# A change to a kernel

A Trainium2 kernel in raw Bass. Each change is traced through the code before it is run; then its result is given, and at the end why.

## The inputs

From the reference program:

~~~python
kernel_name = 'mk_hybrid_d2_jaxref_r8_c7c349'
~~~

The reference program's inputs, by name, type and shape:

~~~text
L0_attn_a_x: float32 [2, 1024, 256]
L0_attn_a_lora_start_indices: int32 [4]
L0_attn_a_Wq: float32 [256, 256]
L0_attn_a_Aq: float32 [4, 16, 256]
L0_attn_a_Bq: float32 [4, 256, 16]
L0_attn_a_Wk: float32 [256, 256]
L0_attn_a_Ak: float32 [4, 16, 256]
L0_attn_a_Bk: float32 [4, 256, 16]
L0_attn_a_Wv: float32 [256, 256]
L0_attn_a_Av: float32 [4, 16, 256]
L0_attn_a_Bv: float32 [4, 256, 16]
L0_attn_a_Wo: float32 [256, 256]
L0_attn_a_Ao: float32 [4, 16, 256]
L0_attn_a_Bo: float32 [4, 256, 16]
L0_attn_b_Wq: float32 [256, 256]
L0_attn_b_Wk: float32 [256, 256]
L0_attn_b_Wv: float32 [256, 256]
L0_attn_b_Wf: float32 [32, 256]
L0_attn_b_bf: float32 [32]
L0_attn_b_Wo: float32 [256, 256]
L0_ffn_lut: float32 [16]
L0_ffn_gate_idx: int32 [688, 256]
L0_ffn_up_idx: int32 [688, 256]
L0_ffn_down_idx: int32 [256, 688]
L1_attn_a_W_qkv: float32 [256, 768]
L1_attn_a_b_qkv: float32 [768]
L1_attn_a_W_out: float32 [256, 256]
L1_attn_a_b_out: float32 [256]
L1_attn_b_gamma: float32 [256]
L1_attn_b_beta: float32 [256]
L1_attn_b_W_in: float32 [256, 384]
L1_attn_b_b_in: float32 [384]
L1_attn_b_W_out: float32 [128, 256]
L1_attn_b_b_out: float32 [256]
L1_attn_b_W_skip: float32 [256, 256]
L1_attn_b_b_skip: float32 [256]
L1_ffn_W_fc: float32 [1024, 256]
L1_ffn_W_proj: float32 [256, 1024]
~~~

## The kernel

This version passes the check below. Parts that the changes do not touch are left out, as marked.

~~~python
from contextlib import ExitStack
import numpy as np
import concourse.bass as bass
from concourse import mybir
F32 = mybir.dt.float32
F32R = mybir.dt.float32r
BF16 = mybir.dt.bfloat16
I32 = mybir.dt.int32
ACT = mybir.ActivationFunctionType
ALU = mybir.AluOpType
AX = mybir.AxisListType.X
P = 128
BATCH, SEQ, DIM = 2, 1024, 256
TILES = SEQ // P
KD = DIM // P
CHUNK = 512
CHUNKS = SEQ // CHUNK
EPS = 1e-5
N_LORA, RANK = 4, 16
LR = N_LORA * RANK
LUT = 16
INTER = 688
IT = -(-INTER // P)
NL = KD * 2 * INTER + IT * DIM
HIDDEN = 1024
HT = HIDDEN // P
GROUP = 64
SCAN = 128
GH = 4
SLOTS = 4
PAIRS = [(0, 0), (0, 1), (0, 2), (1, 0), (1, 1), (2, 0)]
NP = len(PAIRS)
RUNS = [(0, 3), (3, 2), (5, 1)]
WHOLE, HALF_ROWS = 128, 64
# ... lines 35 to 40 stand in the diff
class Phase:
    def __init__(self, nc, old):
        self.nc, self.old, self.ctx, self.mine = nc, old, ExitStack(), []
    def sem(self, name):
        s = self.ctx.enter_context(self.nc.semaphore(name))
        self.mine.append(s)
        return s
    def __enter__(self):
        self.ctx.__enter__()
        return self
    def block(self):
        b = self.ctx.enter_context(self.nc.Block())
        return b
    def clear_old(self, eng):
        for s in self.old:
            eng.sem_clear(s)
        self.old.clear()
    def __exit__(self, *a):
        self.ctx.__exit__(*a)
        self.old.extend(self.mine)
def build(nc, io, out, upto=99):
    old = []
    with ExitStack() as ctx:
        def sb(name, shape, dt=F32):
            return ctx.enter_context(nc.sbuf_tensor(name, shape, dt))
        x = sb("x", [P, TILES, DIM])
        xn = sb("xn", [P, 3, DIM])
        un = sb("un", [P, 3, DIM])
        stats = sb("stats", [P, 2, TILES, 6])
        mv = sb("mv", [P, 2, TILES, 2])
        var = sb("var", [P, 2, TILES])
        sd = sb("sd", [P, 2, TILES])
        rstd = sb("rstd", [P, 2, TILES])
        rms = sb("rms", [P, 3, TILES])
        xnT = sb("xnT", [P, KD, SEQ])
        attn_tok = sb("attn_tok", [P, TILES, DIM])
# ... lines 77 to 85 stand in the diff
        wA = sb("wA", [P, 4, KD, DIM])
        wB = sb("wB", [P, 4, KD, DIM])
        wC = sb("wC", [P, 4, KD, DIM])
        wf = sb("wf", [P, KD, 32])
        bf = sb("bf", [P, 1])
        nbf = sb("nbf", [P, 1])
        carry = sb("carry", [P, P])
        bqk = sb("bqk", [P, 2, KD])
        bv = sb("bv", [P, DIM])
        bo = sb("bo", [P, DIM])
        wL_hi = sb("wL_hi", [P, NL], F32R)
        w1T = sb("w1T", [P, KD, HIDDEN], F32R)
        w2T = sb("w2T", [P, HT, DIM], F32R)
        win = sb("win", [P, KD, 3 * SCAN])
        wout = sb("wout", [P, DIM])
        wskip = sb("wskip", [P, KD, DIM])
        bin_ = sb("bin", [P, 3])
        gb = sb("gb", [P, 2, KD])
        bos = sb("bos", [P, 2, DIM])
        cs = sb("cs", [P, 2, SEQ])
        rot = sb("rot", [P, P])
        idf = sb("idf", [P, P])
        idb = sb("idb", [P, P], BF16)
        minus_idb = sb("minus_idb", [P, P], BF16)
# ... lines 110 to 116 left out
        ps = ctx.enter_context(nc.psum_tensor("ps", [P, 8, CHUNK], F32))
        with ExitStack() as part:
            psb_ = lambda name, shape, dt=F32: part.enter_context(nc.sbuf_tensor(name, shape, dt))
            arena_q, arena_k, probs = psb_("arena_q", [P, 8192]), psb_("arena_k", [P, 8192]), psb_("probs", [P, 4, 2, CHUNK])
        with ExitStack() as part:
            psb_ = lambda name, shape, dt=F32R: part.enter_context(nc.sbuf_tensor(name, shape, dt))
# ... lines 123 to 128 left out
        with ExitStack() as part:
            psb_ = lambda name, shape, dt=F32R: part.enter_context(nc.sbuf_tensor(name, shape, dt))
# ... lines 131 to 134 left out
        with ExitStack() as part:
            psb_ = lambda name, shape, dt=F32R: part.enter_context(nc.sbuf_tensor(name, shape, dt))
            x_hi, x_lo = psb_("x_hi", [P, KD, SEQ]), psb_("x_lo", [P, KD, SEQ])
            h_hi, h_lo = psb_("h_hi", [P, HT, SEQ]), psb_("h_lo", [P, HT, SEQ])
        with ExitStack() as part:
            psb_ = lambda name, shape, dt=F32: part.enter_context(nc.sbuf_tensor(name, shape, dt))
# ... lines 141 to 144 left out
        def psb(bank, rows, cols):
            return ps[0:rows, bank, :].bitcast(BF16)[:, 0:cols]
        parts_d = nc.dram_tensor("parts_scratch", [2, KD, CHUNKS, 3, P, CHUNK], BF16, kind="Internal").ap()
        cparts_d = nc.dram_tensor("gates_scratch", [3, 32, SEQ], BF16, kind="Internal").ap()
        wlo_d = nc.dram_tensor("wlo_scratch", [P, NL], F32, kind="Internal").ap()
        def lora(ph, name, room, banks):
# ... lines 151 to 158 left out
            def dve_mask(dve):
                n_chain = [0]
                def settle(ins):
                    n_chain[0] += 1
                    ins.then_inc(chain, 1)
                    dve.wait_ge(chain, n_chain[0])
                dve.wait_ge(lora_ld, 32)
                settle(dve.tensor_scalar(pick_row[:, 0:4], starts[:], row_no[:, 0:1], None, ALU.is_le))
                settle(dve.tensor_reduce(pick_row[:, 4:5], pick_row[:, 0:4], AX, ALU.add))
                settle(dve.tensor_scalar(pick_row[:, 5:6], pick_row[:, 4:5], -1.0, 0.0, ALU.add, ALU.max))
                settle(dve.tensor_tensor(pick_row[:, 6:7], pick_row[:, 5:6], adapter[:], ALU.is_equal))
                settle(dve.tensor_scalar(row_no[:], row_no[:], 1.0, None, ALU.add))
                dve.tensor_scalar(la, la, pick_row[:, 6:7], None, ALU.mult).then_inc(masked, 1)
# ... lines 172 to 189 left out
        def prologue():
            with Phase(nc, old) as ph:
# ... lines 192 to 261 left out
                def _(dve):
                    n_tern = [0]
                    def ternary(m, i):
# ... lines 265 to 273 left out
                        elif i == 1:
                            ins = dve.tensor_scalar(s_bf, s_sum, 1.0 / GROUP, 1e-8, ALU.mult, ALU.max)
                        elif i == 2:
                            ins = dve.tensor_copy(s_sc, s_bf)
                        elif i == 3:
                            ins = dve.tensor_scalar(s_t, s_sc, 257.0 / 512.0, None, ALU.mult)
                        elif i == 4:
                            ins = dve.tensor_tensor(three(pos), three(wraw[:, m, :]), bc(s_t), ALU.is_gt)
                        elif i == 5:
                            ins = dve.tensor_tensor(three(pos), three(pos), bc(s_sc), ALU.mult)
                        else:
                            dve.wait_ge(absd, 3 * m + 3)
                            ins = dve.tensor_tensor(wb[:, m, :], pos, neg[:, m * 2048 // 2:(m + 1) * 2048 // 2].bitcast(BF16), ALU.mult)
# ... lines 287 to 289 left out
                    dve.tensor_tensor(lut_lo[:], lutb[:], lut_hi[:].bitcast(F32), ALU.subtract).then_inc(lut_parts, 1)
# ... lines 291 to 299 left out
                    for r, (c0, n) in enumerate(rounds):
                        for v in range(LUT):
# ... lines 302 to 304 left out
                            dve.tensor_scalar(hits[:, q % 3, 0:n], idx[:, c0:c0 + n], float(v), None, ALU.is_equal).then_inc(hit_ready, 1)
# ... lines 306 to 319 left out
                    dve.tensor_scalar(nbf[:], bf[:], -1.0, None, ALU.mult)
                @block.scalar
                def _(act):
# ... lines 323 to 326 left out
                    def diagonals(q):
                        if q >= 4:
                            act.wait_ge(decoding, q - 3)
                        for part, lut in enumerate((lut_hi, lut_lo)):
                            a = act.activation(diag[:, q % 4, part, :], idf[:], ACT.Copy, scale=lut[:, q % LUT:q % LUT + 1].bitcast(F32))
# ... lines 332 to 375 left out
                def _(pe):
                    def turn_weights(m, j):
# ... lines 378 to 385 left out
                        for k in range(KD):
                            for i in range(2):
                                if m == 0:
                                    src = wb[:, 0, (2 * j + i) * DIM + k * P:(2 * j + i) * DIM + (k + 1) * P]
                                    at = (k * 2 + i) * P
                                else:
                                    src = wb[:, 1, k * HIDDEN + (2 * j + i) * P:k * HIDDEN + (2 * j + i + 1) * P]
                                    at = (i * 2 + k) * P
                                t = pe.transpose(psb(TR + q % 2, P, 1024)[:, at:at + P], src, idb[:])
                        t.then_inc(tr_ready, 1)
                    for r, (c0, n) in enumerate(rounds):
                        for v in range(LUT):
# ... lines 398 to 407 left out
                            for part in range(2):
                                for b in range(3):
                                    m = min(CHUNK, n - b * CHUNK)
                                    mm = pe.matmul(ps[:, 3 * part + b, 0:m], diag[:, q % 4, part, :], hits[:, q % 3, b * CHUNK:b * CHUNK + m],
# ... lines 412 to 417 left out
        def row_tiles(ph, name, kind, w=None, bias=(), norms=1, split=None, before=None, row=0, hidden=None):
# ... lines 419 to 450 left out
            def pe(pe, next_job=lambda pe, i: None, late=None):
# ... lines 452 to 477 left out
                def turn(t):
# ... lines 479 to 481 left out
                    for j, src in enumerate((xn, un)[0:norms]):
                        for k in range(KD):
                            at = (2 * j + k) * P
                            tr = pe.transpose(ps[:, 4 + t % 2, at:at + P], src[:, t % 3, k * P:(k + 1) * P], idf[:])
# ... lines 486 to 499 left out
            def dve(dve, next_job=lambda dve, i: None, late=None):
                n_chain = [0]
                def settle(ins):
                    n_chain[0] += 1
                    ins.then_inc(chain, 1)
                    dve.wait_ge(chain, n_chain[0])
                def residual(t):
# ... lines 507 to 512 left out
                    if kind == "tern":
                        hidden.wait_scale(dve, t)
                        dve.scalar_tensor_tensor(out=x[:, t, :], in0=po, scalar=rms[:, 2, t:t + 1], in1=x[:, t, :],
                                                 op0=ALU.mult, op1=ALU.add).then_inc(x_new, 1)
# ... lines 517 to 519 left out
                def measure(t, j):
                    settle(dve.bn_stats(stats[:, j, t, :], x[:, t, :] if j == 0 else xn[:, t % 3, :]))
                    settle(dve.bn_aggr(mv[:, j, t, :], stats[:, j, t, :]))
                    dve.tensor_scalar(var[:, j, t:t + 1], mv[:, j, t, 1:2], EPS, None, ALU.add).then_inc(var_ready[j], 1)
                def normalise(t, j):
                    dve.wait_ge(sd_ready[j], t + 1)
                    settle(dve.reciprocal(rstd[:, j, t:t + 1], sd[:, j, t:t + 1]))
# ... lines 527 to 529 left out
                    dve.tensor_scalar(dst[:, t % 3, :], src, mv[:, j, t, 0:1], rstd[:, j, t:t + 1],
                                      ALU.subtract, ALU.mult).then_inc(n_ready[j], 1)
                    if j < norms - 1:
                        dve.wait_ge(n_ready[j], t + 1)
                def keep_rest(t):
                    dve.wait_ge(kept, t + 1)
                    tok = slice(t * P, (t + 1) * P)
                    dve.tensor_tensor(split[1][:, :, tok], ps[:, 4 + t % 2, 0:DIM].rearrange("p (k n) -> p k n", k=KD),
                                      split[0][:, :, tok].bitcast(F32), ALU.subtract).then_inc(rest_kept, 1)
# ... lines 539 to 594 left out
        def lut_hidden(ph, name, before):
            wlo_loaded, gu_ready, silu_ready, h_ready, hi_ready, lo_ready = (
                ph.sem(f"{name}_{s}") for s in ("wlo_loaded", "gu_ready", "silu_ready", "h_ready", "hi_ready", "lo_ready"))
            jobs = [(i, c) for c in range(CHUNKS) for i in range(IT)]
            bank = lambda n: (6, 0, 2)[n % 3]
            def wait_tokens(pe, t):
                if t == 0:
                    pe.wait_ge(h_ready, len(jobs) - 1)
                if t % (TILES // CHUNKS) == 0:
                    pe.wait_ge(hi_ready, IT * (t // (TILES // CHUNKS) + 1))
                    pe.wait_ge(lo_ready, IT * (t // (TILES // CHUNKS) + 1))
            def sp(sp):
                sp.dma_start(wL_lo[:].bitcast(F32), wlo_d).then_inc(wlo_loaded, 16)
            def pe_job(pe, n):
                i, c = jobs[n]
                r, tok = min(P, INTER - i * P), slice(c * CHUNK, (c + 1) * CHUNK)
                if i == 0:
                    before.wait_turned(pe, (c + 1) * TILES // CHUNKS)
# ... lines 613 to 621 left out
                for g in range(2):
                    for at, (k, wp, xp) in enumerate(parts):
                        mm = pe.matmul(ps[0:r, bank(n) + g, :], gate_up(wp)[:, k, g * INTER + i * P:g * INTER + i * P + r],
                                       xp[:, k, tok], start=(at == 0), stop=(at == len(parts) - 1))
                mm.then_inc(gu_ready, 1)
            def act_job(act, n):
                if n < len(jobs):
# ... lines 629 to 633 left out
                    act.activation(h_ring[0:r, n % 4, :], ps[0:r, bank(n), :], ACT.Silu).then_inc(silu_ready, 1)
# ... lines 635 to 639 left out
            def dve_job(dve, n):
                if n < len(jobs):
                    r = min(P, INTER - jobs[n][0] * P)
                    dve.wait_ge(silu_ready, n + 1)
                    dve.tensor_tensor(h_ring[0:r, n % 4, :], ps[0:r, bank(n) + 1, :], h_ring[0:r, n % 4, :],
                                      ALU.mult).then_inc(h_ready, 1)
                if 1 <= n <= len(jobs):
# ... lines 647 to 650 left out
                    dve.tensor_tensor(lh_lo[0:r, i, tok], h_ring[0:r, (n - 1) % 4, :], lh_hi[0:r, i, tok].bitcast(F32),
                                      ALU.subtract).then_inc(lo_ready, 1)
# ... lines 653 to 655 left out
        def tern_hidden(ph, name, before):
# ... lines 657 to 659 left out
            jobs = [(m, c) for c in range(CHUNKS) for m in range(HT)]
            bank = lambda n: (2, 3, 6)[n % 3]
            r_ring, SUMS = u_sb, 7
            per = TILES // CHUNKS
            total = un[:].rearrange("p b n -> p (b n)")[:, 0:CHUNK]
            LAG = 4
            used = lambda n: (HT - 1) * jobs[n][1] + max(jobs[n][0], 1)
            def wait_tokens(pe, t):
                if t % per == 0:
                    pe.wait_ge(hi_ready, HT * (t // per + 1))
                    pe.wait_ge(lo_ready, HT * (t // per + 1))
            def wait_scale(dve, t):
                if t % per == 0:
                    dve.wait_ge(scale_ready, t // per + 1)
            def pe_job(pe, n):
                if n < len(jobs):
                    m, c = jobs[n]
                    if m == 0:
                        before.wait_turned(pe, (c + 1) * per)
# ... lines 679 to 683 left out
                    for i, (k, xp) in enumerate(parts):
                        mm = pe.matmul(ps[:, bank(n), :], w1T[:, k, m * P:(m + 1) * P], xp[:, k, c * CHUNK:(c + 1) * CHUNK],
                                       start=(i == 0), stop=(i == len(parts) - 1))
                    mm.then_inc(f_ready, 1)
                for c in range(CHUNKS):
                    if n == HT * (c + 1) + LAG - 1:
# ... lines 690 to 692 left out
                        for t in range(per):
                            mm = pe.matmul(ps[:, SUMS, c * per + t:c * per + t + 1], total[:, t * P:(t + 1) * P], onesf[:, 0:1],
                                           start=True, stop=True)
                        mm.then_inc(summed, 1)
            def act_job(act, n):
                if n < len(jobs):
# ... lines 699 to 702 left out
                    act.activation(r_ring[:, n % 2, :], ps[:, bank(n), :], ACT.Relu).then_inc(relu_ready, 1)
# ... lines 704 to 712 left out
                for c in range(CHUNKS):
                    if n == HT * (c + 1) + LAG - 1:
                        act.wait_ge(ms_ready, c + 1)
                        act.activation(rms[:, 1, c * per:(c + 1) * per], rms[:, 0, c * per:(c + 1) * per], ACT.Sqrt).then_inc(root_ready, 1)
            def dve_job(dve, n):
                if n < len(jobs):
                    dve.wait_ge(relu_ready, n + 1)
                    if n >= 4:
                        dve.wait_ge(added, used(n - 4))
                    dve.scalar_tensor_tensor(out=h_ring[:, n % 4, :], in0=ps[:, bank(n), :], scalar=0.0, in1=r_ring[:, n % 2, :],
                                             op0=ALU.max, op1=ALU.mult).then_inc(h_ready, 1)
                if 1 <= n <= len(jobs):
# ... lines 725 to 728 left out
                    dve.tensor_tensor(h_lo[:, m, tok], h_ring[:, (n - 1) % 4, :], h_hi[:, m, tok].bitcast(F32),
                                      ALU.subtract).then_inc(lo_ready, 1)
                for c in range(CHUNKS):
                    if n == HT * (c + 1) + LAG - 1:
                        of = slice(c * per, (c + 1) * per)
                        dve.wait_ge(summed, c + 1)
                        dve.tensor_scalar(rms[:, 0, of], ps[:, SUMS, of], 1.0 / HIDDEN, float(np.finfo(np.float32).eps),
                                          ALU.mult, ALU.add).then_inc(ms_ready, 1)
                        dve.wait_ge(root_ready, c + 1)
                        dve.reciprocal(rms[:, 2, of], rms[:, 1, of]).then_inc(scale_ready, 1)
            def pool(pool):
                for n, (m, c) in enumerate(jobs):
# ... lines 741 to 745 left out
                    if used(n) > 1:
                        pool.wait_ge(added, used(n) - 1)
# ... lines 748 to 753 left out
        def scan(ph, before):
# ... lines 755 to 758 left out
            def wait_tokens(pe, t):
                if t % (TILES // CHUNKS) == 0:
                    pe.wait_ge(y_ready, t // (TILES // CHUNKS) + 1)
            def pe_job(pe, n):
                c, e = n // 3, n % 3
                if e == 0:
                    before.wait_turned(pe, (c + 1) * TILES // CHUNKS)
# ... lines 766 to 773 left out
            def act(act):
                for c in range(CHUNKS):
# ... lines 776 to 780 left out
            def dve(dve):
                for c in range(CHUNKS):
                    tok = slice(c * CHUNK, (c + 1) * CHUNK)
                    dve.wait_ge(gate_done, 2 * c + 1)
                    dve.tensor_scalar(oma[:, tok], alpha[:, tok], -1.0, 1.0, ALU.mult, ALU.add).then_inc(one_minus, 1)
                    dve.wait_ge(g_ready, 3 * c + 2)
                    dve.scalar_tensor_tensor(out=ab[:, tok], in0=ps[:, banks[c][1], :], scalar=bin_[:, 1:2], in1=alpha[:, tok],
                                             op0=ALU.add, op1=ALU.mult).then_inc(ab_ready, 1)
                    dve.wait_ge(one_minus, c + 1)
                    dve.wait_ge(ab_ready, c + 1)
                    dve.tensor_tensor_scan(hs[:, tok], oma[:, tok], ab[:, tok],
                                           hs[:, c * CHUNK - 1:c * CHUNK] if c else 0.0, ALU.mult, ALU.add).then_inc(h_ready, 1)
                    dve.wait_ge(gate_done, 2 * c + 2)
                    dve.wait_ge(h_ready, c + 1)
                    dve.tensor_tensor(yT[:, tok], hs[:, tok], tc[:, tok], ALU.mult).then_inc(y_ready, 1)
            st = Stage()
            st.n, st.pe_job, st.act, st.dve, st.wait_tokens = 3 * CHUNKS, pe_job, act, dve, wait_tokens
# ... lines 798 to 800 left out
        def plan(rows, rope, bias):
            per_tile = GH * rows // P
            PASS1 = []
            for half in range(2):
                for t in range(4 * half, TILES):
                    n = min(P * (t + 1) - CHUNK * half, CHUNK)
                    per = min(CHUNK // n, per_tile)
                    for slot in range(0, per_tile, per):
                        for side in range(P // rows):
                            PASS1.append((half, n, side, slot, per, t, t // 4 == half))
            PASS2 = [(c, j) for c in range(CHUNKS) for j in range(4 * (c + 1))]
# ... lines 812 to 816 left out
            for b in range(len(PASS1)):
                due = (b + 1) / len(PASS1) - AHEAD
                ahead = 1 if due > 0 else 2
                EARLY += ahead == 2
                at = min(i for i, e in enumerate(ends) if e > due + ahead - 1 - 1e-9)
                DEAL[at // 4][at % 4].append((ahead, b))
            last = max(i for i in range(4 * len(PASS2)) if (1, len(PASS1) - 1) in DEAL[i // 4][i % 4])
            TURN_MAX = last + TURN_LAG
            JOBS = [(a, dt, c) for dt in range(KD) for c in range(CHUNKS) for a in range(2)]
            FIRST = len(JOBS) // KD
# ... lines 827 to 842 left out
            START = len(PASS1) + EARLY
            job_banks, early_banks = ((4, 5, 0, 1), (2, 3)) if rope else ((2, 3, 4, 5), (0, 1))
            def p1_bank(i):
                if i < FIRST_C:
                    return early_banks[i % 2]
                return (job_banks + early_banks)[(i - FIRST_C) % 6] if i < START else P1_RING[(i - START) % 3]
            def p1_before(i):
                if i >= START:
                    return max(i - 2, START)
                return max((j for j in range(max(0, i - 8), i) if p1_bank(j) == p1_bank(i)), default=-1) + 1
            pl = Plan()
            pl.rows, pl.per_tile, pl.masks = rows, per_tile, masks_whole if rows == WHOLE else masks_half
            pl.PASS1, pl.PASS2, pl.DEAL, pl.EARLY, pl.TURN_MAX = PASS1, PASS2, DEAL, EARLY, TURN_MAX
            pl.JOBS, pl.FIRST, pl.START, pl.p1_bank, pl.p1_before = JOBS, FIRST, START, p1_bank, p1_before
# ... lines 857 to 860 left out
        def attention(ph, name, d, w, before, ffn, scale=1.0, rope=False, bias=False, gates=False, rows=WHOLE):
            pl = plan(rows, rope, bias)
            sides, per_tile, masks = P // rows, pl.per_tile, pl.masks
            PASS1, PASS2, DEAL, EARLY, TURN_MAX = pl.PASS1, pl.PASS2, pl.DEAL, pl.EARLY, pl.TURN_MAX
            JOBS, FIRST, START, p1_bank, p1_before = pl.JOBS, pl.FIRST, pl.START, pl.p1_bank, pl.p1_before
            PE_JOBS, ACT_JOBS, FRONT, job_bank = pl.PE_JOBS, pl.ACT_JOBS, pl.FRONT, pl.job_bank
            used = SLOTS * per_tile * SEQ // 2
            mparts = mparts_sb[:].rearrange("p (s r n) -> p s r n", s=sides, r=3)
            aug_q, aug_k = (a[:, 0:used].bitcast(BF16).rearrange("p (s c h t) -> p s c h t", s=SLOTS, c=CHUNKS, h=per_tile)
                            for a in (arena_q, arena_k))
            heads = DIM // d
            groups = heads // GH
            LAST_RING = START + (groups - 1) * len(PASS1) - EARLY + (groups - 1) + 2 * (groups - 1) - 1
# ... lines 874 to 879 left out
            m_row = rows - 3 if gates else data
            gate_row = m_row - 3
            pad = gate_row - data
            rows1, rows2 = m_row, m_row + 3
# ... lines 884 to 894 left out
            first_loaded = [sem(f"first_loaded{c}") for c in range(CHUNKS)]
            loaded = [sem(f"loaded{s}") for s in range(SLOTS)]
            placed = [sem(f"placed{s}") for s in range(2)]
            filled, p1_ready, p1_free, mp_ready, turned, mT_ready = (
                sem(s) for s in ("filled", "p1_ready", "p1_free", "mp_ready", "turned", "mT_ready"))
            if sides == 1:
# ... lines 901 to 904 left out
            n_load = sides * 2 * len(RUNS) if sides > 1 else NP + len(RUNS)
            pieces = CHUNKS if sides > 1 else 1
            QK, V, ACC, MISC = 2, 6, 6, 7
# ... lines 908 to 914 left out
            lag = 2 if sides == 1 else 1
# ... lines 916 to 922 left out
            g_pt = arena_k[:, 8192 - 384:8192].bitcast(BF16).rearrange("p (r n) -> p r n", r=3)
            def sp(sp):
# ... lines 925 to 931 left out
                def load_chunk(g, c, landed):
                    s, dt, h0 = g % SLOTS, g * GH // in_tile, g * GH % in_tile
                    flat = lambda a: a.rearrange("p h t -> p (h t)")
                    for side in range(sides):
                        r0, at = side * rows, h0 + side * per_tile
                        src = lambda a: parts_d[a, dt, c].rearrange("r (e h) t -> r e h t", h=in_tile)[:, :, at:at + per_tile, :]
                        for part, (r, n) in enumerate(RUNS):
                            if sides > 1:
                                one = src(0)[part].rearrange("e h t -> e (h t)")
                                sp.dma_start(flat(aug_q[r0 + r * d:r0 + (r + n) * d, s, c, :, :]),
                                             one.unsqueeze(0).to_broadcast([n, d, per_tile * CHUNK])).then_inc(landed, 16)
                            else:
                                for copy in range(r, r + n):
                                    sp.dma_start(flat(aug_q[copy * d:(copy + 1) * d, s, c, :, :]),
                                                 src(0)[part].rearrange("e h t -> e (h t)")).then_inc(landed, 16)
                            sp.dma_start(flat(aug_k[r0 + r * d:r0 + (r + n) * d, s, c, :, :]),
                                         src(1)[0:n].rearrange("r e h t -> (r e) (h t)")).then_inc(landed, 16)
                def load(g):
                    s, dt, h0 = g % SLOTS, g * GH // in_tile, g * GH % in_tile
                    if g >= SLOTS:
                        sp.wait_ge(p2_ready, 2 * len(PASS2) * (g - SLOTS + 1))
                    if sides > 1:
                        for c in range(CHUNKS):
                            load_chunk(g, c, loaded[s])
                        return
                    flat = lambda a: a.rearrange("p c h t -> p c (h t)")
                    def src(a, r, n):
                        of = parts_d[a, dt].rearrange("c r (e h) t -> r e c h t", h=in_tile)[r:r + n, :, :, h0:h0 + GH, :]
                        return of.rearrange("r e c h t -> (r e) c (h t)")
                    for part, (r, n) in enumerate(RUNS):
                        for copy in range(r, r + n):
                            sp.dma_start(flat(aug_q[copy * d:(copy + 1) * d, s]), src(0, part, 1)).then_inc(loaded[s], 16)
                        sp.dma_start(flat(aug_k[r * d:(r + n) * d, s]), src(1, 0, n)).then_inc(loaded[s], 16)
                def fill_rows():
                    if ffn:
                        sp.wait_ge(before.po_ready, TILES)
# ... lines 968 to 974 stand in the diff
                def place(g):
                    sp.wait_ge(mT_ready, g + 1)
                    for side in range(sides):
                        of = 96 // sides
                        sp.dma_start(aug_q[m_row + side * rows:m_row + side * rows + 3, g % SLOTS],
                                     mT[of * side:of * side + of, g % 2, :]).then_inc(placed[g % 2], 16)
                def store_gates():
                    sp.wait_ge(gate_parts, 4)
                    for q in range(4):
                        sp.dma_start(cparts_d[:, :, 256 * q:256 * q + 256].rearrange("r p n -> p r n"),
                                     g_pt[32 * q:32 * q + 32]).then_inc(gstored, 16)
                def load_gates(g):
                    if g == 0:
                        sp.wait_ge(gstored, 64)
                        sp.wait_ge(filled, 16 * sides * 3)
                    for side in range(sides):
                        at = g * GH + side * per_tile
                        for c in range(CHUNKS):
                            sp.dma_start(aug_k[side * rows + gate_row:side * rows + gate_row + 3, g % SLOTS, c, :, :],
                                         cparts_d[:, at:at + per_tile, c * CHUNK:(c + 1) * CHUNK]).then_inc(gates_in[g % SLOTS], 16)
                fill_rows()
                for c in range(CHUNKS):
                    if c and gates:
# ... lines 998 to 1022 left out
            def pool(pool):
                pool.memset(vh[:, :, :, 0:1], 1.0).then_inc(ones, 1)
                pool.wait_ge(ones, 1)
                if rope:
                    for n, (a, dt, c) in enumerate(JOBS):
# ... lines 1028 to 1030 left out
                        pool.tensor_tensor(fcos[:, n % 2], f[:, n % 2], cs[:, 0, c * CHUNK:(c + 1) * CHUNK],
                                           ALU.mult).then_inc(cos_ready, 1)
                for step in range(groups * len(PASS2)) if sides == 1 else ():
# ... lines 1034 to 1041 left out
            def pe_project(pe, n):
                a, dt, c = JOBS[n]
                if n < 4:
                    before.wait_turned(pe, (c + 1) * TILES // CHUNKS)
# ... lines 1046 to 1049 left out
                bank = QK + n % 2 if rope else job_bank(n)
                for k in range(KD):
                    mm = pe.matmul(ps[:, bank, :], w[:, a, k, dt * P:(dt + 1) * P], xnT[:, k, c * CHUNK:(c + 1) * CHUNK],
# ... lines 1053 to 1060 left out
            def cast(act, n, part):
                kw = {"bias": bqk[:, JOBS[n][0], JOBS[n][1]:JOBS[n][1] + 1]} if bias else {}
                act.activation(pt[n][:, part], ps[:, job_bank(n), :], ACT.Identity if bias else ACT.Copy,
                               **kw).then_inc((cast1, cast2, cast3)[part], 1)
# ... lines 1065 to 1077 left out
            def pe(pe, skip):
                n1, n_blocks, n2 = [0], [0], [0]
                def ring_bank():
                    i = n1[0]
                    n1[0] += 1
# ... lines 1083 to 1087 left out
                    return p1_bank(i)
                def pass1(g, b):
                    half, n, side, slot, per, t, masked = PASS1[b]
                    i = n_blocks[0]
                    n_blocks[0] += 1
                    s, r0 = g % SLOTS, side * rows
# ... lines 1094 to 1097 left out
                    if i == 0:
                        pe.wait_ge(filled, 16 * sides * (3 if gates else 1))
                    if b == 0 and gates:
                        pe.wait_ge(gates_in[s], 16 * sides * CHUNKS * (g // SLOTS + 1))
# ... lines 1102 to 1105 left out
                    bank = ps[:, ring_bank(), 0:per * n].rearrange("p (h n) -> p h n", h=per)
                    for h in range(per):
                        mm = pe.matmul(bank[:, h, :], aug_q[r0:r0 + rows1, s, t // 4, slot + h, t % 4 * P:(t % 4 + 1) * P],
                                       aug_k[r0:r0 + rows1, s, half, slot + h, 0:n],
                                       start=(h == 0), stop=(h == per - 1 and not masked), skip_group_check=True)
                    if masked:
                        for r in range(sides):
                            later = masks[r0:r0 + rows, 1, r, r * rows:P]
                            mm = pe.matmul(bank[:, :, n - P + r * rows:n], masks[r0:r0 + rows, 0, r, :],
                                           later.unsqueeze(1).to_broadcast([rows, per, P - r * rows]),
                                           start=False, stop=(r == sides - 1), skip_group_check=True)
                    mm.then_inc(p1_ready, 1)
                def pass2(g, k, pair):
# ... lines 1119 to 1121 left out
                    if k == 0 and pair == 0:
                        pe.wait_ge(placed[g % 2], 16 * sides * (g // 2 + 1))
# ... lines 1124 to 1131 left out
                    bank = score_bank(i)
                    def scores(a):
                        h = pl.pairs[pair][a]
                        r0, slot = h // per_tile * rows, h % per_tile
                        return pe.matmul(ps[:, bank + a, 0:N], aug_k[r0:r0 + rows2, s, j // 4, slot, j % 4 * P:(j % 4 + 1) * P],
                                         aug_q[r0:r0 + rows2, s, c, slot, q0 - c * CHUNK:q0 - c * CHUNK + N], start=True, stop=(sides == 1 or j < 4 * c))
                    def mask(a, r):
                        r0 = pl.pairs[pair][a] // per_tile * rows
                        return pe.matmul(ps[:, bank + a, 0:(r + 1) * rows], masks[r0:r0 + rows, 0, r, :],
                                         masks[r0:r0 + rows, 2, r, 0:(r + 1) * rows], start=False, stop=(r == sides - 1))
                    scores(0)
                    mm = scores(1)
                    if sides > 1 and j >= 4 * c:
                        for r in range(sides):
# ... lines 1146 to 1148 left out
                def values(g, k):
# ... lines 1150 to 1155 left out
                    if sides == 1 and j >= 4 * c:
# ... lines 1157 to 1161 left out
                    for h in range(GH):
                        pair, a = next((p, hs.index(h)) for p, hs in enumerate(pl.pairs) if h in hs)
                        mm = pe.matmul(ps[32 * h:32 * h + M, ACC, q0 - c * CHUNK:CHUNK], vh[:, j, g * GH + h, :],
                                       prob(2 * step + pair)[:, a, 0:N], start=(j == 0), stop=(j == 4 * c + 3))
                    mm.then_inc(pv_done, 1)
                def turn_out(g, c):
                    pe.wait_ge(u_ready, 2 * g + c + 1)
                    bank = ring_bank()
                    for t in range(4):
                        tr = pe.transpose(ps[:, bank, t * P:(t + 1) * P], u_sb[:, c, t * P:(t + 1) * P], idf[:])
                    tr.then_inc(turned, 1)
                def turn_max(g):
                    pe.wait_ge(mp_ready, g + 1)
                    if g == 0:
                        pe.wait_ge(v_kept, TILES)
                    bank = ring_bank() if g else MISC
                    pe.transpose(psb(bank, 96, P), mparts_sb[:], idb[:]).then_inc(turned, 1)
# ... lines 1179 to 1195 left out
                def rest(n, part):
                    pe.wait_ge((cast1, cast2)[part], n + 1)
                    pe.matmul(ps[:, job_bank(n), :], minus_idb[:], pt[n][:, part], start=False, stop=True,
                              skip_group_check=True).then_inc((rem1, rem2)[part], 1)
# ... lines 1200 to 1233 left out
                for g in range(groups):
                    for k in range(len(PASS2)):
                        prev = (g, k - lag) if k >= lag else (g - 1, len(PASS2) + k - lag)
                        for place in range(4):
# ... lines 1238 to 1241 left out
                            for ahead, b in DEAL[k][place]:
                                if g + ahead < groups:
                                    pass1(g + ahead, b)
# ... lines 1245 to 1281 left out
                    if 2 * g + c >= 2:
                        act.wait_ge(normed, 2 * g + c - 1)
                    act.activation(u_sb[:, c, :], ps[:, ACC, :], ACT.Copy).then_inc(u_ready, 1)
                for g in range(groups):
                    for k, (c, j) in enumerate(PASS2):
                        N = (c + 1) * CHUNK - max(c * CHUNK, j * P)
                        for pair in range(2):
                            i = n2[0]
                            n2[0] += 1
                            act.wait_ge(p2_ready, i + 1)
                            if i >= ring and pair == 0:
                                act.wait_ge(pv_done, g * len(PASS2) + k - lag)
                            b = score_bank(i)
                            act.activation(prob(i)[:, :, 0:N], ps[:, b:b + 2, 0:N], ACT.Exp, scale=scale).then_inc(exp_done, 1)
                        if k == lag + 3:
                            keep(g, 0)
                        if k == lag - 1 and g:
                            keep(g - 1, 1)
                keep(groups - 1, 1)
            def dve(dve):
                n1, n_blocks, n_chain, n_turned = [0], [0], [0], [0]
                def settle(ins):
                    n_chain[0] += 1
                    ins.then_inc(chain, 1)
# ... lines 1306 to 1334 stand in the diff
                    bank = p1_bank(n1[0]) if g else MISC
                    if g >= 2:
                        dve.wait_ge(placed[g % 2], 16 * sides * (g // 2))
                    dve.tensor_copy(mT[0:96, g % 2, :], psb(bank, 96, P)).then_inc(mT_ready, 1)
                    dve.wait_ge(mT_ready, g + 1)
                    if g:
                        n1[0] += 1
                        dve.engine_nop().then_inc(p1_free, 1)
                def normalise(g, c):
                    n_turned[0] += 1
                    dve.wait_ge(turned, n_turned[0])
                    bank = p1_bank(n1[0]) if n1[0] < LAST_RING else MISC
                    o = ps[:, bank, :].rearrange("p (t h e) -> p t h e", t=4, h=GH)
                    n1[0] += 1
                    settle(dve.reciprocal(rec[:], o[:, :, :, 0]))
                    if g == 0 and c == 0:
                        wait_stored(dve, len(JOBS))
                    dst = attn_tok[:, 4 * c:4 * c + 4, g * GH * d:(g + 1) * GH * d].rearrange("p t (h e) -> p t h e", h=GH)
                    dve.tensor_tensor(dst, o[:, :, :, 1:M], rec[:].unsqueeze(3).to_broadcast([P, 4, GH, d]), ALU.mult).then_inc(normed, 1)
                    dve.wait_ge(normed, 2 * g + c + 1)
                    dve.engine_nop().then_inc(p1_free, 1)
                def source(n):
                    c = JOBS[n][2]
                    dve.wait_ge(r_ready, n + 1)
                    dve.tensor_tensor(fsin[:, n % 2], ps[:, job_bank(n), :], cs[:, 1, c * CHUNK:(c + 1) * CHUNK],
                                      ALU.mult).then_inc(roped, 1)
# ... lines 1361 to 1370 left out
                    dve.wait_ge(gact, 4)
                    dve.tensor_tensor_scan(g_cum, g_min, g_log, 0.0, ALU.add, ALU.add).then_inc(summed, 1)
                def gate_split():
                    dve.wait_ge(summed, 1)
                    dve.wait_ge(carried, 1)
                    dve.tensor_scalar(g_cum, g_cum, ps[:, V + 1, 0:1], 1.0 / scale, ALU.add, ALU.mult).then_inc(gate_parts, 1)
                    dve.wait_ge(gate_parts, 1)
                    dve.tensor_copy(g_pt[:, 0], g_cum).then_inc(gate_parts, 1)
                    dve.wait_ge(gate_parts, 2)
                    dve.tensor_tensor(g_rem, g_cum, g_pt[:, 0], ALU.subtract).then_inc(gdve, 1)
                    dve.wait_ge(gdve, 1)
                    dve.tensor_copy(g_pt[:, 1], g_rem).then_inc(gate_parts, 1)
                    dve.wait_ge(gate_parts, 3)
                    dve.tensor_tensor(g_pt[:, 2], g_rem, g_pt[:, 1], ALU.subtract).then_inc(gate_parts, 1)
                if rope:
                    for n in range(len(JOBS)):
                        source(n)
                if gates:
                    gate_sums()
                    gate_split()
                for what, n in FRONT:
                    if what == "v" and bias:
                        biased_values(n)
                    elif what == "max":
# ... lines 1395 to 1401 stand in the diff
                for g in range(groups):
                    for k in range(len(PASS2)):
                        for place in range(4):
                            for ahead, b in DEAL[k][place]:
# ... lines 1406 to 1412 stand in the diff
                            normalise(g, 0)
                        if k == lag and g:
                            normalise(g - 1, 1)
                normalise(groups - 1, 1)
            st = Stage()
            st.sp, st.pool, st.pe_project, st.act_project, st.pe, st.act = sp, pool, pe_project, act_project, pe, act
            st.dve = dve
            return st
        EARLY_JOBS = 2
        def attention_segment(name, first_rows, d, w, ffn=False, **kw):
            with Phase(nc, old) as ph:
                r1 = row_tiles(ph, f"{name}_r1", **first_rows, split=(lx_hi, lx_lo) if ffn else None)
                if ffn:
                    hid = lut_hidden(ph, f"{name}_lut", r1)
                    r2 = row_tiles(ph, f"{name}_r2", "lut", before=r1, hidden=hid)
                    EARLY_HID = 3
                att = attention(ph, name, d, w, r2 if ffn else r1, ffn, **kw)
                block = ph.block()
                @block.sync
                def _(sp):
                    ph.clear_old(sp)
                    r1.sp(sp)
                    if ffn:
                        hid.sp(sp)
# ... lines 1437 to 1541 left out
        for i, s in enumerate(old):
            engines[i % len(engines)].sem_clear(s)
        old.clear()
        nc.all_engine_barrier()
def constants():
    d = 16
    pos = np.arange(SEQ, dtype=np.float32)
    inv = np.float32(10000.0) ** (-np.arange(0, d, 2, dtype=np.float32) / np.float32(d))
    ang = pos[None, :] * inv.astype(np.float32)[:, None]
    cos, sin = np.cos(ang).astype(np.float32), np.sin(ang).astype(np.float32)
    in_tile = P // d
    cs = np.concatenate([np.repeat(cos, 2 * in_tile, 0), np.repeat(sin, 2 * in_tile, 0)], axis=1)
    rot = np.zeros((P, P), np.float32)
    for e in range(0, d, 2):
        for h in range(in_tile):
            rot[(e + 1) * in_tile + h, e * in_tile + h] = -1.0
            rot[e * in_tile + h, (e + 1) * in_tile + h] = 1.0
    later = np.triu(np.ones((P, P)), 1)
    def masks(rows):
        pieces = [np.tile(m.reshape(P // rows, rows, P).swapaxes(0, 1), (P // rows, 1, 1))
                  for m in (np.eye(P), later * NEG, later.T * NEG)]
        bits = np.stack(pieces, axis=1).astype(np.float32).view(np.uint32) + np.uint32(0x8000)
        return np.ascontiguousarray((bits >> 16).astype(np.uint16).reshape(P, -1).view(np.float32))
    q_h = np.arange(P)
# ... lines 1566 to 1572 stand in the diff
    a, b, c, s = (lambda n, p=p: g[p + n] for p in ("L0_attn_a_", "L0_attn_b_", "L1_attn_a_", "L1_attn_b_"))
    T = lambda m: np.ascontiguousarray(m.T)
    col = lambda v: np.ascontiguousarray(v.reshape(-1, P).T)
    hd = DIM // 16
    def eh(m, d):
        return np.swapaxes(m.reshape(-1, KD, P // d, d), 2, 3).reshape(m.shape)
    w3 = c("W_qkv").reshape(DIM, 16, 3, hd)
    b3 = c("b_qkv").reshape(16, 3, hd)
    lb = lambda n: a(f"B{n}").transpose(0, 2, 1).reshape(LR, DIM)
    arrays = {
        "x": g["L0_attn_a_x"],
        "wA": np.concatenate([eh(T(a(f"W{n}")), hd) if n in "qk" else T(a(f"W{n}")) for n in "qkvo"]),
        "loraA": np.concatenate([a(f"A{n}").reshape(LR, DIM) for n in "qkvo"]),
        "loraB": np.concatenate([eh(lb(n), hd) if n in "qk" else lb(n) for n in "qkvo"]),
        "starts": a("lora_start_indices"),
        "wB": np.concatenate([eh(T(b(f"W{n}")), 8) if n in "qk" else T(b(f"W{n}")) for n in "qkvo"]),
        "wf": T(b("Wf")), "bf": b("bf").reshape(-1, 1),
        "lut": g["L0_ffn_lut"],
        "gu_idx": np.concatenate([T(g["L0_ffn_gate_idx"]), T(g["L0_ffn_up_idx"])], axis=1),
        "down_idx": T(g["L0_ffn_down_idx"]),
        "wC": np.concatenate([eh(w3[:, :, n, :].reshape(DIM, DIM), hd) for n in range(2)]
                             + [w3[:, :, 2, :].reshape(DIM, DIM), c("W_out")]),
        "bqk": np.concatenate([col(eh(b3[:, n].reshape(-1), hd)) for n in range(2)], axis=1),
        "bv": b3[:, 2].reshape(-1), "bo": c("b_out"),
        "gb": np.concatenate([col(s("gamma")), col(s("beta"))], axis=1),
# ... lines 1598 to 1602 left out
    return {k: np.ascontiguousarray(v) for k, v in arrays.items()}
# ... lines 1604 to 1613 left out
~~~

## The check

Each version is built for the chip and then run in the instruction-level simulator with its race detector on. The run must end, and the outputs must be finite and agree with the reference within bounds. A version can fail by a data race, a semaphore race, a deadlock, NaN or inf, wrong values, a read of memory that it has not written, or a refusal by the build. The simulator fills memory that was never written with NaN and refuses most reads of bytes that still belong to an earlier tile.

## Change 1, to the kernel above

~~~diff
--- before.py
+++ after.py
@@ -35,6 +35,7 @@
 P1_RING = (0, 1, 7)
 RING = 8192
 NEG = -1e30
+MINUS_ONE_PAIR = float(np.array(0xBF80BF80, np.uint32).view(np.float32))
 ONE_PAIR = float(np.array(0x3F803F80, np.uint32).view(np.float32))
 class Stage:
     attnT_ready = None
@@ -77,9 +78,8 @@
         attnT = sb("attnT", [P, 2, KD, P])
         v_aug = sb("v_aug", [P, TILES, 288])
         u_sb = sb("u_sb", [P, 2, CHUNK])
-        mx = sb("mx", [P, 2, 2, TILES, GH])
-        nm = sb("nm", [P, GH * TILES])
-        nres = sb("nres", [P, GH * TILES])
+        mx = sb("mx", [P, 2, 2, GH * TILES])
+        mres = sb("mres", [P, GH * TILES])
         mparts_sb = sb("mparts", [P, 3 * GH * TILES], BF16)
         mT = sb("mT", [P, 2, P], BF16)
         rec = sb("rec", [P, 4, GH])
@@ -968,7 +968,7 @@
                     for side in range(sides):
                         r0 = side * rows
                         const = lambda i, n: io["fill"][i:i + 1, 0:used].to_broadcast([n, used])
-                        sp.dma_start(arena_k[r0 + m_row:r0 + m_row + 3, 0:used], const(0, 3)).then_inc(filled, 16)
+                        sp.dma_start(arena_k[r0 + m_row:r0 + m_row + 3, 0:used], const(2, 3)).then_inc(filled, 16)
                         if gates:
                             sp.dma_start(arena_k[r0 + data:r0 + gate_row, 0:used], const(1, pad)).then_inc(filled, 16)
                             sp.dma_start(arena_q[r0 + data:r0 + m_row, 0:used], const(0, pad + 3)).then_inc(filled, 16)
@@ -1306,29 +1306,25 @@
                     dve.wait_ge(chain, n_chain[0])
                 def maxima(g, b):
                     half, n, side, slot, per, t, masked = PASS1[b]
-                    bank, h0 = p1_bank(n1[0]), side * per_tile + slot
+                    bank = p1_bank(n1[0])
+                    at = ((side * CHUNKS + t // 4) * per_tile + slot) * 4 + t % 4
                     n1[0] += 1
                     n_blocks[0] += 1
                     dve.wait_ge(p1_ready, n_blocks[0])
-                    dve.tensor_reduce(mx[:, g % 2, half, t, h0:h0 + per],
+                    dve.tensor_reduce(mx[:, g % 2, half, at:at + 4 * (per - 1) + 1:4],
                                       ps[:, bank, 0:per * n].rearrange("p (h n) -> p h n", h=per), AX, ALU.max).then_inc(p1_free, 1)
-                def minus_max(g):
+                def split_max(g):
                     dve.wait_ge(p1_free, n1[0])
-                    m = mx[:, g % 2]
-                    settle(dve.tensor_tensor(m[:, 0, 4:, :], m[:, 0, 4:, :], m[:, 1, 4:, :], ALU.max))
-                    of = GH * TILES // sides
-                    for side in range(sides):
-                        settle(dve.tensor_scalar(nm[:, side * of:side * of + of].rearrange("p (c h t) -> p c h t", c=CHUNKS, h=per_tile),
-                                                 m[:, 0, :, side * per_tile:(side + 1) * per_tile].rearrange("p (c t) h -> p c h t", c=CHUNKS),
-                                                 -1.0, None, ALU.mult))
+                    m, other = (mx[:, g % 2, half].rearrange("p (s c n) -> p s c n", s=sides, c=CHUNKS) for half in range(2))
+                    settle(dve.tensor_tensor(m[:, :, 1], m[:, :, 1], other[:, :, 1], ALU.max))
                     if g:
                         dve.wait_ge(mT_ready, g)
                     part = lambda r: mparts[:, :, r]
-                    nm_view, nres_view = (a[:].rearrange("p (s n) -> p s n", s=sides) for a in (nm, nres))
-                    settle(dve.tensor_copy(part(0), nm_view))
-                    settle(dve.tensor_tensor(nres_view, nm_view, part(0), ALU.subtract))
-                    settle(dve.tensor_copy(part(1), nres_view))
-                    dve.tensor_tensor(part(2), nres_view, part(1), ALU.subtract).then_inc(mp_ready, 1)
+                    m_view, res_view = (a.rearrange("p (s n) -> p s n", s=sides) for a in (mx[:, g % 2, 0], mres[:]))
+                    settle(dve.tensor_copy(part(0), m_view))
+                    settle(dve.tensor_tensor(res_view, m_view, part(0), ALU.subtract))
+                    settle(dve.tensor_copy(part(1), res_view))
+                    dve.tensor_tensor(part(2), res_view, part(1), ALU.subtract).then_inc(mp_ready, 1)
                 def keep_max(g):
                     n_turned[0] += 1
                     dve.wait_ge(turned, n_turned[0])
@@ -1395,7 +1391,7 @@
                         maxima(0, n)
                 dve.wait_ge(v_kept, TILES)
                 dve.memset(ps[:, ACC, :], 0.0).then_inc(clean, 1)
-                minus_max(0)
+                split_max(0)
                 keep_max(0)
                 for b in range(EARLY):
                     maxima(1, b)
@@ -1406,7 +1402,7 @@
                                 if g + ahead < groups:
                                     maxima(g + ahead, b)
                                     if b == len(PASS1) - 1:
-                                        minus_max(g + ahead)
+                                        split_max(g + ahead)
                             if 4 * k + place == TURN_MAX and g + 1 < groups:
                                 keep_max(g + 1)
                         if k == lag + 4:
@@ -1566,7 +1562,7 @@
     carry = ((q_h[:, None] % 32 == q_h[None, :] % 32) & (q_h[:, None] // 32 < q_h[None, :] // 32)).astype(np.float32)
     return {"carry": carry, "cs": cs.astype(np.float32), "rot": rot, "id_f": np.eye(P, dtype=np.float32),
             "masks_whole": masks(WHOLE), "masks_half": masks(HALF_ROWS),
-            "fill": np.repeat(np.array([[ONE_PAIR], [0.0]], np.float32), RING, 1),
+            "fill": np.repeat(np.array([[ONE_PAIR], [0.0], [MINUS_ONE_PAIR]], np.float32), RING, 1),
             "adapter": np.repeat(np.arange(N_LORA, dtype=np.float32), RANK).reshape(LR, 1)}
 def lay_out(i):
     g = {k: np.asarray(v) for k, v in i.items()}
~~~

### Trace

1. Hunks in order.
- `MINUS_ONE_PAIR`: new constant 0xBF80BF80, two bf16 values of -1.
- Buffers: `mx` goes from [P,2,2,TILES,GH] to [P,2,2,GH*TILES]; `nm` and `nres` leave; `mres` [P,32] arrives.
- `fill_rows`: three `arena_k` rows at `m_row` take fill row 2 instead of row 0; semaphore `filled` unchanged.
- `maxima`: the output index becomes `at`, stepping by 4.
- `minus_max` becomes `split_max`: negation removed, views changed; `chain`, `mT_ready`, `mp_ready` touched.
- Two calls renamed.
- `"fill"` gains a third row.

2. Constant. bf16 -1.0 is 0xBF80, so each fp32 word of `arena_k` holds two bf16 values of -1 after `.bitcast(BF16)`. As a float the word is finite (about -1.004). The `float(...)` round trip through double is exact, and `np.array(..., np.float32)` restores the bits.

3. Space. `mx` was 2*2*8*4 = 128 words and is now 2*2*32 = 128 words. Two 32-word buffers become one, so allocation shrinks by 128 bytes per partition.

4. Fill rows. Is `const(2, 3)` inside the tensor? `io["fill"][2:3, 0:used]` needs row index 2, and the array now has rows 0, 1, 2, each RING = 8192 long. `used = SLOTS*per_tile*SEQ//2` is 8192 for `per_tile` = 4 and 4096 for 2. How `io` takes its shapes is in left-out lines; the printed array does have the row. The other fills keep rows 1 (zeros) and 0 (ones), and their indices did not shift because the new row is appended last. Each side still issues one DMA, or three with gates, each adding 16, matching `16 * sides * (3 if gates else 1)`.

5. Which products see -1? Pass 1 uses `r0:r0 + rows1` with `rows1 = m_row`, which stops before the three rows, so the maxima are unaffected. Pass 2 uses `rows2 = m_row + 3`, where `aug_k` holds -1 and `aug_q` holds the three parts of the maximum put there by `place`. The product is score minus (p0+p1+p2). Before, it was score plus the parts of -m. Rounding to bf16 is symmetric in sign, so the parts are exact negations. The gate rows are filled by `const(0, pad + 3)` into `arena_q` from `data` up to `m_row`, plus the loaded gates in `arena_k`; they end at `m_row` and keep their +1.

6. Index layout. The old `nm` address was side*32/sides + c*per_tile*4 + h*4 + t%4, from "p (c h t)". The new `at` is ((side*2 + t//4)*per_tile + slot)*4 + t%4.
- First block, sides 1, t=0: n = 128, per = min(4,4) = 4, slot 0, at = 0; slice 0:13:4 gives 0, 4, 8, 12: four heads at tile 0.
- Middle, t=2, half 0: n = 384, per = 1, slot 3: at = 14, slice 14:15:4, one element, and old position h*4+t = 14.
- Last, half 1, t=7: n = 512, per = 1, slot 3: at = (4+3)*4+3 = 31, inside 32.
- Sides 2, side 1, t=4, half 1, n=128: per = min(4,2) = 2, at = ((2+1)*2)*4 = 24, slice 24:29:4 gives 24 and 28. The old address is 16 + 8 + 0 = 24, equal.
The reduce output is [P, per] for a [P, per, n] input, as required. SBUF fp32 output at 4-byte alignment is legal, with the partition step in dim 0 only.

7. Do interleaved stepped writes collide? For t=0 and t=1 the words are {0,4,8,12} and {1,5,9,13}: bounding ranges overlap, bytes do not. All come from VectorE, which the Trainium skill describes as a strict FIFO queue. No byte has two writers among the reduces of one group. Whether the race detector counts bytes or ranges is unknown and cannot carry a verdict.

8. Unwritten reads. Half 1 runs t from 4 to 7 only, so in `mx[:, g%2, 1]` the c=0 words are never written. The combine reads `other[:, :, 1]`, only c=1. Half 0 runs t 0..7 and fills all 32 words, and `m_view` reads those. No unwritten word is read.

9. Shapes in `split_max`. `mx[:, g%2, half]` is [P,32]; "p (s c n)" gives n = 16 for sides 1 and 8 for sides 2. `m[:, :, 1]` is [P,s,n] on both inputs and the output. `m_view` and `res_view` are [P, s, 32/s], the same as `mparts[:, :, r]` from "p (s r n)" with r=3 over 96 columns. In-place max uses identical access patterns for in0 and out.

10. Ordering. `dve.wait_ge(p1_free, n1[0])` still precedes the combine, so every reduce has completed. The combine is settled before `tensor_copy(part(0), m_view)`. Copy, subtract and second copy are each settled, so every read-after-write among the combine, the copies and the subtracts has a `chain` wait. The removed block took one or two settles with it, each self-counted by `n_chain`; no value is skipped because increment and expected count move together.

11. Reuse of `mx`. Could `maxima(g+2, b)` overwrite `mx[g%2]` while `split_max(g)` still reads it? The final readers of `mx` are `tensor_copy(part(0), m_view)` and the residual subtract, and both are inside `settle`, so VectorE waits for them before proceeding. For example, `split_max(1)` reads slot 1, and group 3's early blocks come later in program order. The window closes.

12. Reuse of `mres`. Its last reader is the `part(2)` subtract that increments `mp_ready` without a settle. The next write to `mres` comes after `dve.wait_ge(mT_ready, g)`. `mT_ready` for g-1 follows `turned`, which follows `turn_max` waiting on `mp_ready`, so that reader has completed. The same chain guards `mparts` parts 0 to 2.

13. Downstream order. `turn_max` transposes `mparts_sb` into 96 rows and `place` writes rows `of*side` onward into `aug_q`. Since step 6 shows column order unchanged, each part row meets the right head and token. Left-out lines might name `nm` or `nres`; every printed use is replaced.

14. Weighing. No fault was found. The riskiest new access is the direct read of `mx` by the split, closed by the settles on the copy and subtract; the sign change is closed by -1 rows confined to `m_row:m_row + 3`. Residual doubt lies in stepped slicing and the unseen declaration of `fill`. The forecast is a pass.

Verdict before the run: it passes the check (chance of passing: 90 in 100).

### Result

The version passed the check. It also gave the right result on a Trainium2 chip.

## Why change 1 passed

A near version produced NaN or inf:

~~~text
NonfiniteError: dt.float32@ps_set+1024:[[4096, 128], [1, 1024]]_acted has 1 nonfinite elements, 0.000762939453125%
~~~

From that version to this one:

~~~diff
--- before.py
+++ after.py
@@ -36,4 +36,5 @@
 RING = 8192
 NEG = -1e30
+MINUS_ONE_PAIR = float(np.array(0xBF80BF80, np.uint32).view(np.float32))
 ONE_PAIR = float(np.array(0x3F803F80, np.uint32).view(np.float32))
 class Stage:
@@ -1562,5 +1563,5 @@
     return {"carry": carry, "cs": cs.astype(np.float32), "rot": rot, "id_f": np.eye(P, dtype=np.float32),
             "masks_whole": masks(WHOLE), "masks_half": masks(HALF_ROWS),
-            "fill": np.repeat(np.array([[ONE_PAIR], [0.0], [-ONE_PAIR]], np.float32), RING, 1),
+            "fill": np.repeat(np.array([[ONE_PAIR], [0.0], [MINUS_ONE_PAIR]], np.float32), RING, 1),
             "adapter": np.repeat(np.arange(N_LORA, dtype=np.float32), RANK).reshape(LR, 1)}
 def lay_out(i):
~~~

The change moves the minus sign from the maximum to the constant rows, so it could break most easily in the packing. Each fp32 word of `arena_k` is read as two bf16 values through `.bitcast(BF16)`, so both halves must be -1. `MINUS_ONE_PAIR = float(np.array(0xBF80BF80, np.uint32).view(np.float32))` sets both sign bits.

The near version wrote `[-ONE_PAIR]`. Float negation flips only the top bit of 0x3F803F80 and gives 0xBF803F80: one half is -1, the other stays +1. In pass 2, half of the key positions then compute score plus maximum instead of score minus maximum, and `ACT.Exp` can overflow.

The message fits: its shape of 128 by 1024 is that of `ps[:, b:b + 2, 0:N]` at N = 512, and the suffix `_acted` points to the activation. One element of 131072 is the printed 0.00076 percent. It names no instruction, so that `Exp` is the likely place.

The deciding rule, a packed pair needs a sign bit in each half, comes from the code. The rest of the change keeps the column order, since `at` equals the old `nm` address.

The trace in hindsight. The forecast was right. Step 2 decided it, with step 5: both halves are -1, and the rows lie only in `m_row` to `m_row + 3`, which pass 1 does not read. One number in step 2 is false: "about -1.004". The mantissa field 0x00BF80 is 49024, so the word is about -1.0058; nothing rests on it.

Step 14 calls the direct read of `mx` the riskiest access, whereas the near version failed at the constant; step 2 had already closed that line. Step 4 left the shapes in `io` to unseen lines and step 13 left possible uses of `nm` or `nres` to them; the pass settles both. The detector doubt in step 7 is settled for these stepped writes.

To carry over. When a constant packs two bf16 values into one fp32 word and a change negates it, check the sign bit of each half: negating the fp32 value flips only the upper one.
